# A change to a kernel

A Trainium2 kernel in raw Bass. Each change is traced through the code before it is run; then its result is given, and at the end why.

## The inputs

The reference program's inputs, by name, type and shape:

~~~text
x: float32 [8, 256, 128]
ctx_768: float32 [8, 512, 96]
mask_BxS2_bf1: bool [8, 512]
g_xattn: float32 [4]
g_ffn: float32 [4]
L0_xattn_Wq: float32 [128, 128]
L0_xattn_bq: float32 [128]
L0_xattn_Wk: float32 [96, 128]
L0_xattn_bk: float32 [128]
L0_xattn_Wv: float32 [96, 128]
L0_xattn_bv: float32 [128]
L0_xattn_Wo: float32 [128, 128]
L0_xattn_bo: float32 [128]
L0_ffn_W_exp: float32 [128, 512]
L0_ffn_b_exp: float32 [512]
L0_ffn_up_weights: float32 [9, 256, 2, 2]
L0_ffn_up_bias: float32 [512]
L0_ffn_down_weights: float32 [9, 256, 2, 2]
L0_ffn_W_con: float32 [512, 128]
L0_ffn_b_con: float32 [128]
L0_ffn_down_bias: float32 [128]
L1_xattn_Wq: float32 [128, 1024]
L1_xattn_Wk: float32 [96, 1024]
L1_xattn_Wv: float32 [96, 1024]
L1_xattn_Wo: float32 [1024, 128]
L1_xattn_bo: float32 [128]
L1_xattn_q_down: float32 [128, 32]
L1_xattn_q_up: float32 [32, 1024]
L1_xattn_q_alpha: float32 [1]
L1_xattn_k_down: float32 [96, 32]
L1_xattn_k_up: float32 [32, 1024]
L1_xattn_k_alpha: float32 [1]
L1_xattn_v_down: float32 [96, 32]
L1_xattn_v_up: float32 [32, 1024]
L1_xattn_v_alpha: float32 [1]
L1_xattn_o_down: float32 [1024, 32]
L1_xattn_o_up: float32 [32, 128]
L1_xattn_o_alpha: float32 [1]
L1_xattn_Wk_ipa: float32 [96, 1024]
L1_xattn_Wv_ipa: float32 [96, 1024]
L1_ffn_w_router: float32 [128, 8]
L1_ffn_w_up: float32 [7, 128, 512]
L1_ffn_w_gate: float32 [7, 128, 512]
L1_ffn_w_down: float32 [7, 512, 128]
L1_ffn_ws_up: float32 [128, 512]
L1_ffn_ws_gate: float32 [128, 512]
L1_ffn_ws_down: float32 [512, 128]
L2_xattn_Wq: float32 [128, 1024]
L2_xattn_Wk: float32 [96, 1024]
L2_xattn_Wv: float32 [96, 1024]
L2_xattn_Wo: float32 [1024, 128]
L2_xattn_bo: float32 [128]
L2_ffn_col_emb: float32 [16, 128]
L2_ffn_gate_w1: float32 [128, 64]
L2_ffn_gate_b1: float32 [64]
L2_ffn_gate_w2: float32 [64, 16]
L2_ffn_gate_b2: float32 [16]
L2_ffn_W_cols: float32 [16, 128, 32]
L2_ffn_b_cols: float32 [16, 32]
L2_ffn_proj_w: float32 [512, 128]
L2_ffn_proj_b: float32 [128]
L2_ffn_ln_g: float32 [128]
L2_ffn_ln_b: float32 [128]
L3_xattn_Wq: float32 [128, 128]
L3_xattn_Wk: float32 [96, 128]
L3_xattn_Wv: float32 [96, 128]
L3_xattn_Wo: float32 [128, 128]
L3_ffn_Wr: float32 [128, 8]
L3_ffn_br: float32 [8]
L3_ffn_W_up: float32 [4, 128, 341]
L3_ffn_b_up: float32 [4, 341]
L3_ffn_W_down: float32 [8, 341, 128]
L3_ffn_b_down: float32 [8, 128]
~~~

## The kernel

This version passes the check below. Parts that the changes do not touch are left out, as marked.

~~~python
from contextlib import ExitStack
import numpy as np
import concourse.bass as bass
from concourse import mybir
ALU = mybir.AluOpType
ACT = mybir.ActivationFunctionType
AXX = mybir.AxisListType.X
F32 = mybir.dt.float32
F16 = mybir.dt.float16
BF16 = mybir.dt.bfloat16
U8 = mybir.dt.uint8
U32 = mybir.dt.uint32
I32 = mybir.dt.int32
P = 128
B, SQ, D = 8, 256, 128
SK, DC = 512, 96
# ... lines 17 to 19 left out
HEADS = 16
HG = 4
# ... lines 22 to 27 left out
W_SCALE = 64.0
# ... lines 29 to 31 left out
def alloc(nc, ctx, name):
    def sb(n, shape, dt=F32):
        return ctx.enter_context(nc.sbuf_tensor(f"{name}_{n}", shape, dt))
    def ps(n, shape, dt=F32):
        return ctx.enter_context(nc.psum_tensor(f"{name}_{n}", shape, dt))
# ... lines 37 to 43 left out
def at_batch(ap, b):
    return ap[b] if isinstance(b, int) else ap[bass.ds(b, 1)].rearrange("a p n -> (a p) n")
LEAD = 10
STEPS = B * HEADS
# ... lines 48 to 55 stand in the diff
        self.shift_k = MASK_K if mask else 1.0
        self.turns = {}
        for key in self.bank_order():
            self.turns[key] = len(self.turns)
    def bank_uses(self, n):
        b, h = divmod(n, HEADS)
        out = []
        if h % 4 == 1 and 0 <= (n + 3) // HG < STEPS // HG:
            out.append(("MT", (n + 3) // HG))
# ... lines 65 to 71 left out
    def steps(self):
        return range(-LEAD, STEPS + 11)
# ... lines 74 to 80 left out
def narrow_attention(nc, sh, dram, res, const, folding=None):
    x_res, gates = res
    ident, identh, ones, eps, dense = const
    clip, mask = sh.clip, sh.mask
    rk = DC + 1 if sh.bias else DC
    with ExitStack() as ctx:
        sb, ps, sem = alloc(nc, ctx, sh.name)
# ... lines 88 to 93 left out
        stats, mv = sb("stats", [P, NT, 6]), sb("mv", [P, NT, 2])
        lnv, rstd = sb("lnv", [P, NT]), sb("rstd", [P, NT])
# ... lines 96 to 111 left out
        loaded, preset, stats_ready, rstd_ready = sem("loaded"), sem("preset"), sem("stats_ready"), sem("rstd_ready")
# ... lines 113 to 139 left out
        def _(sp):
# ... lines 141 to 144 left out
            def stack_k(p):
# ... lines 146 to 149 left out
                for s, part in enumerate((k_hi, k_lo, k_hi)):
                    sp.dma_start(rows[s], part[:, :]).then_inc(k_written, 16)
# ... lines 152 to 158 left out
            def stack_q(p):
# ... lines 160 to 163 left out
                for s, part in enumerate((q_hi, q_hi, q_lo)):
                    sp.dma_start(rows[s], part[:, :]).then_inc(q_written, 16)
# ... lines 166 to 170 left out
            for dst, src in loads:
                sp.dma_start(dst, src).then_inc(loaded, 16)
# ... lines 173 to 182 left out
        def _(pool):
            def normalise(p):
                if p >= 1:
                    full(pool, ("XT", p - 1))
                for t in range(QT):
                    at = p * QT + t
                    ins = pool.tensor_scalar(xn[:, t, :], x_res[:, at, :], mv[:, at, 0:1], rstd[:, at:at + 1],
                                             ALU.subtract, ALU.mult)
                ins.then_inc(xn_ready, 1)
            def split_max(k):
                raw, kept, out = neg_max[k % 4][:, :, :], kept_max[:, :, :], shift_parts[k % 2]
                first, second = (out[:, :, :, 25 + i].rearrange("p t h -> p h t") for i in range(2))
                pool.wait_ge(max_ready, HG * (k + 1))
# ... lines 196 to 199 left out
                if clip:
                    least, most = -CLAMP / sh.scale, (CLAMP - CLIP_ROOM) / sh.scale
                    pool.tensor_scalar(first, raw, least, most, ALU.max, ALU.min)
                    pool.tensor_scalar(kept, raw, least, most, ALU.max, ALU.min).then_inc(parts_step, 1)
                else:
                    pool.tensor_scalar(first, raw, 1.0 / sh.shift_k, None, ALU.mult)
# ... lines 206 to 212 stand in the diff
            pool.wait_ge(zeroed, 1)
            for v in vst:
                sums = v[:, :, :, 2 * sh.dh:2 * sh.dh + 2].rearrange("p c (s i j) w -> p (c s) i j w", s=2, i=2)
# ... lines 216 to 219 left out
            pool.wait_ge(rstd_ready, 2)
            normalise(0)
            normalise(1)
            for n in sh.steps():
                b, h = divmod(n, HEADS)
                if n % 4 == 3 and 0 <= (n + 5) // HG < STEPS // HG:
                    split_max((n + 5) // HG)
                if h == 12 and 2 <= b + 3 < B:
                    normalise(b + 3)
                if clip and 0 <= n < STEPS and not sh.dve_caps(n):
                    pool.wait_ge(exp_ready, 2 * n + 2)
                    pr = probs[n % PROBS][:, :, :]
# ... lines 232 to 243 stand in the diff
                full(act, key)
                name, p = key
                if name == "XT":
                    act.copy(xnT[:, :], bank[:, 0:SQ]).then_inc(bank_free, 1)
                elif name == "Q":
                    if p:
                        act.wait_ge(q_written, 48 * p)
                    act.activation(q_hi[:, :], bank[:, 0:SQ], ACT.Identity, bias=bq[:, 0:1]).then_inc(q_hi_ready, 1)
                elif name == "K":
                    if p:
                        act.wait_ge(k_written, 16 * k_writes * p)
                    act.copy(k_hi[:, :], bank[:, :]).then_inc(k_hi_ready, 1)
                elif name == "V":
                    if p >= 3:
                        act.wait_ge(pv_ready, NG * (p - 2))
                    dst = vst[p % 3][:, :, :, :].rearrange("p c (s i j) w -> p (c s) i j w", s=2, i=2)
                    src = bank[:, :].rearrange("p (c i j d) -> p c i j d", c=2 * KC, i=2, j=HG)
                    act.copy(dst[:, :, 0, :, 0:sh.dh], src[:, :, 0])
                    act.copy(dst[:, :, 1, :, sh.dh:2 * sh.dh], src[:, :, 1]).then_inc(bank_free, 1)
            act.wait_ge(stats_ready, 2)
            act.activation(lnv[:, :], mv[:, :, 1], ACT.Ln, bias=eps[:, 0:1]).then_inc(rstd_ready, 1)
            act.wait_ge(rstd_ready, 1)
            act.activation(rstd[:, :], lnv[:, :], ACT.Exp, scale=-0.5).then_inc(rstd_ready, 1)
# ... lines 267 to 271 left out
            for n in sh.steps():
# ... lines 273 to 278 left out
                if 0 <= n < STEPS:
                    if n >= PROBS:
                        act.wait_ge(pv_ready, (n - PROBS) // HG + 1)
                    for half in range(2):
                        act.wait_ge(st_ready, 2 * n + half + 1)
                        act.activation(probs[n % PROBS][:, 2 * half:2 * half + 2, :], st_ps[half][:, :, :], ACT.Exp,
                                       scale=sh.scale).then_inc(exp_ready, 1)
# ... lines 286 to 289 left out
        def _(pe):
# ... lines 291 to 354 left out
            def values(k, c):
                p, g = divmod(k, NG)
                s, i = divmod(g, 2)
                if c == 0:
                    if g == 0 and p:
                        pe.wait_ge(u_ready, p)
                    if g == 0:
                        been_read(pe, ("V", p))
                    if clip:
                        n_dve = dve_caps_upto(HG * (k + 1))
                        wait(pe, capped_dve, n_dve)
                        wait(pe, capped_pool, HG * (k + 1) - n_dve)
                    else:
                        pe.wait_ge(exp_ready, 2 * HG * (k + 1))
                for j in range(HG):
                    h = HG * g + j
                    ins = pe.matmul(u_ps[32 * j:32 * j + 32, s, :], vst[p % 3][:, c, h, :],
                                    probs[(HG * k + j) % PROBS][:, c, :], start=(i == 0 and c == 0),
                                    stop=(i == 1 and c == KC - 1), skip_group_check=True)
                if c == KC - 1:
                    ins.then_inc(pv_ready, 1)
            def keep_busy(r, count):
                for _ in range(count):
                    pe.matmul(row_ps[r % 2][:, 0, :], dense[:, 0:P], dense[:, :], start=True, stop=True)
            keep_busy(1, sh.opening_fill[0])
            pe.wait_ge(loaded, 16 * len(loads))
            pe.wait_ge(preset, 2)
            for key in sh.opening():
                use(key)
                keep_busy(1, sh.opening_fill[1])
            for n in sh.steps():
# ... lines 386 to 392 stand in the diff
                    if n + LEAD < STEPS:
                        row_scores(n + LEAD, half)
                    if 0 <= n < STEPS:
                        key_scores(n, half)
                if HG <= n < STEPS + HG:
                    values((n - HG) // HG, n % HG)
# ... lines 399 to 401 left out
        def _(dve):
            def take(key):
                full(dve, key)
                name, p = key
                if name == "Q":
                    dve.wait_ge(q_hi_ready, p + 1)
                    if p:
                        dve.wait_ge(q_written, 48 * p)
                    dve.scalar_tensor_tensor(q_lo[:, :], bank[:, 0:SQ], bq[:, 0:1], q_hi[:, :], ALU.add, ALU.subtract)\
                       .then_inc(bank_free, 1)
                elif name == "K":
                    dve.wait_ge(k_hi_ready, p + 1)
                    if p:
                        dve.wait_ge(k_written, 16 * k_writes * p)
                    dve.tensor_tensor(k_lo[:, :], bank[:, :], k_hi[:, :], ALU.subtract).then_inc(bank_free, 1)
                elif name == "MT":
                    u = p // NG
                    dst = qst[u % 3][:, p % NG, :]
                    dve.tensor_tensor(dst, bank[:, :].bitcast(F16)[:, 0:SQ], dst, ALU.add).then_inc(bank_free, 1)
                elif name == "S":
                    dve.reciprocal(r_sum[:, :], bank[:, 0:4 * HEADS]).then_inc(inverted, 1)
                    dve.wait_ge(inverted, p + 1)
                    dve.tensor_copy(r_rows[:, :, :, :].rearrange("p t s (h d) -> p (t s h) d", d=sh.dh),
                                    r_sum[:, :].unsqueeze(2).broadcast_to([P, 4 * HEADS, sh.dh])).then_inc(bank_free, 1)
                elif name == "R":
                    dve.tensor_tensor(attn[:, :, :], u_sb[:, :, :], bank[:, :].rearrange("p (s q) -> p s q", s=2),
                                      ALU.mult).then_inc(bank_free, 1)
                elif name == "OP":
                    x = x_res[:, p * QT:(p + 1) * QT, :]
                    dve.scalar_tensor_tensor(x, bank[:, 0:QT * D].rearrange("p (t n) -> p t n", t=QT),
                                             gates[:, sh.gate:sh.gate + 1], x, ALU.mult, ALU.add).then_inc(bank_free, 1)
            if sh.bias:
# ... lines 434 to 437 left out
            for part in shift_parts:
                ins = dve.memset(part[:, :, :, :], 0.0)
            ins.then_inc(preset, 1)
            for t in range(NT):
                ins = dve.bn_stats(stats[:, t, :], x_res[:, t, :])
            ins.then_inc(stats_ready, 1)
            dve.wait_ge(stats_ready, 1)
            for t in range(NT):
                ins = dve.bn_aggr(mv[:, t, :], stats[:, t, :])
            ins.then_inc(stats_ready, 1)
            dve.wait_ge(loaded, 16 * len(loads))
# ... lines 449 to 455 stand in the diff
                    if r % HG == 0 and r >= 4 * HG:
                        full(dve, ("MT", r // HG - 4))
                    dve.wait_ge(rows_ready, r + 1)
                    dve.tensor_reduce(neg_max[r // HG % 4][:, r % HG, :], row_ps[r % 2][:, :, :], AXX, ALU.max, negate=True)\
                       .then_inc(max_ready, 1)
                for key in sh.bank_uses(n):
                    if key[0] in ("Q", "K", "MT", "S", "R", "OP"):
                        take(key)
                if clip and 0 <= n < STEPS and sh.dve_caps(n):
                    dve.wait_ge(exp_ready, 2 * n + 2)
# ... lines 466 to 476 stand in the diff
R_SCALE = 2048.0
FOLDED = HEADS + 4
class Wide:
    def __init__(self, name, ipa, gate):
        self.name, self.ipa, self.gate = name, ipa, gate
        self.scale = 64 ** -0.5
        self.keys = SK - IPA if ipa else SK
        self.turns, self.hi_turns = {}, {}
        for n in self.steps():
            for key in self.mid_uses(n) + self.end_uses(n):
                self.turns[key] = len(self.turns)
                if key[0] in ("K", "Q", "XT"):
                    self.hi_turns[key] = len(self.hi_turns)
    def steps(self):
        return range(-8, LAST_PAIR + 7)
    def mid_uses(self, n):
        out = [("K", n + KEYS_LEAD)] if 0 <= n + KEYS_LEAD < LAST_PAIR else []
        if n % 2 and 0 <= n + 1 < LAST_PAIR:
            out.append(("MT", (n + 1) // 2))
        return out
    def end_uses(self, n):
        out = []
        if n % 2 == 0 and 0 <= n + KEYS_LEAD < LAST_PAIR:
            out.append(("Q", (n + KEYS_LEAD) // 2))
        v = (n // 2, 1) if n % 2 == 0 else ((n + 1) // 2, 0)
        if 0 <= v[0] < LAST_PAIR // 2:
            out.append(("V",) + v)
        b, at = divmod(n, PAIRS)
        if at == 0 and b + 1 < B:
            out.append(("XT", b + 1))
        if self.ipa and at == 3 and 0 <= b < B:
            out.append(("SI", b))
        if self.ipa and at == 1 and 0 <= b - 1 < B:
            out.append(("PT", b - 1))
        if at in (3, 4) and 0 <= b - 1 < B:
            out += [("R", b - 1, 2 * (at - 3)), ("R", b - 1, 2 * (at - 3) + 1)]
        if at == 6 and 0 <= b - 1 < B:
            out.append(("OP", b - 1))
        return out
def wide_attention(nc, sh, dram, res, const):
    x_res, gates = res
    ident, identh, ones, eps = const
    ipa = sh.ipa
    inner = HEADS * 64
    with ExitStack() as ctx:
        sb, ps, sem = alloc(nc, ctx, sh.name)
# ... lines 523 to 531 left out
        stats, mv = sb("stats", [P, NT, 6]), sb("mv", [P, NT, 2])
        lnv, rstd = sb("lnv", [P, NT]), sb("rstd", [P, NT])
# ... lines 534 to 544 left out
        folded = [sb(f"folded{i}", [P, SQ]) for i in range(FOLDED)]
# ... lines 546 to 567 left out
        loaded, preset, lora_ready, merged = sem("loaded"), sem("preset"), sem("lora_ready"), sem("merged")
# ... lines 569 to 571 left out
        stats_ready, rstd_ready, xn_ready = sem("stats_ready"), sem("rstd_ready"), sem("xn_ready")
# ... lines 573 to 607 left out
        def _(sp):
# ... lines 609 to 613 left out
            for dst, src in loads:
                sp.dma_start(dst, src).then_inc(loaded, 16)
# ... lines 616 to 626 left out
        def _(pool):
# ... lines 628 to 635 left out
            def add_up(h):
# ... lines 637 to 645 left out
                pool.tensor_tensor(folded[h % FOLDED][:, :], fold[:, 0, :], fold[:, 1, :], ALU.add).then_inc(folded_ready, 1)
# ... lines 647 to 672 left out
        def _(act):
            def take(key):
                name = key[0]
                if name in ("MT", "R", "OP", "SI"):
                    return
                full(act, key)
                bank, free = bank_of(key)
                if name == "XT":
                    if ipa:
                        act.copy(xnT[key[1] % 2][:, :], bank[:, 0:SQ])
                    act.copy(xnT_hi[:, :], bank[:, 0:SQ]).then_inc(hi_ready, 1)
                elif name == "K":
                    act.activation(k_hi[key[1] % 8][:, :], bank[:, :], ACT.Copy, scale=1.0 / W_SCALE).then_inc(hi_ready, 1)
                elif name == "Q":
                    act.activation(q_hi[key[1] % 4][:, :, :].rearrange("p m q -> p (m q)"), bank[:, :], ACT.Copy,
                                   scale=1.0 / W_SCALE).then_inc(hi_ready, 1)
                elif name == "V":
                    i = key[2]
                    act.activation(vst[key[1] % 3][:, 2 * i:2 * i + 2, :].rearrange("p c n -> p (c n)"), bank[:, :], ACT.Copy,
                                   scale=1.0 / W_SCALE).then_inc(free, 1)
                elif name == "PT":
                    act.copy(pt_ipa[:, :], bank[0:64, 0:SQ]).then_inc(free, 1)
            def exponentials(n, half):
# ... lines 696 to 700 left out
                for hh in range(2):
                    fill = 4 * n + 2 * half + hh
                    act.wait_ge(st_ready[hh], 2 * n + half + 1)
                    act.activation(probs[:, (2 * n + hh) % 8, 2 * half:2 * half + 2, :], st_ps[fill % 2][:, :, :], ACT.Exp,
                                   scale=sh.scale).then_inc(exp_ready, 1)
            act.wait_ge(stats_ready, 2)
            act.activation(lnv[:, :], mv[:, :, 1], ACT.Ln, bias=eps[:, 0:1]).then_inc(rstd_ready, 1)
            act.wait_ge(rstd_ready, 1)
            act.activation(rstd[:, :], lnv[:, :], ACT.Exp, scale=-0.5).then_inc(rstd_ready, 1)
            act.wait_ge(merged if ipa else loaded, 1 if ipa else 16 * len(loads))
            for pair, w, r in ((wk_pair, wk, DC), (wq_pair, wq, P), (wv_pair, wv, DC)):
                act.activation(pair[0][0:r, :], w[0:r, :], ACT.Copy, scale=W_SCALE).then_inc(split_hi, 1)
            for n in sh.steps():
# ... lines 714 to 733 left out
                if ipa and at == 5 and 0 <= b < B:
                    been_read(act, ("SI", b))
                    act.activation(e_ipa[:, :, :], s_ipa[:, :, :], ACT.Exp, scale=sh.scale).then_inc(ipa_exp, 1)
# ... lines 737 to 739 left out
        def _(pe):
# ... lines 741 to 841 left out
            def values(p):
                b = p // PAIRS
                pe.wait_ge(exp_ready, 4 * p + 4)
                wait(pe, u_ready, p)
                if p % PAIRS == 1:
                    wait(pe, sums_taken, b)
                if p % 2 == 0:
                    been_read(pe, ("V", p // 2, 0))
                    been_read(pe, ("V", p // 2, 1))
                for c in range(KC):
                    for hh in range(2):
                        at = 64 * (2 * (p % 2) + hh)
                        ins = pe.matmul(u_ps[64 * hh:64 * hh + 64, 0, :], vst[p // 2 % 3][:, c, at:at + 64],
                                        probs[:, (2 * p + hh) % 8, c, :], start=(c == 0), stop=(c == KC - 1),
                                        skip_group_check=True)
                ins.then_inc(pv_ready, 1)
# ... lines 858 to 865 left out
            pe.wait_ge(loaded, 16 * len(loads))
# ... lines 867 to 898 left out
            for n in sh.steps():
                b, at = divmod(n, PAIRS)
                r = n + ROWS_LEAD
                if 0 <= r < LAST_PAIR:
                    row_scores(r, 0)
                if 0 <= n < LAST_PAIR:
# ... lines 905 to 914 stand in the diff
                if 0 <= n < LAST_PAIR:
                    key_scores(n, 1)
                for key in sh.end_uses(n):
                    use(key)
        @block.vector
        def _(dve):
            def take(key):
# ... lines 922 to 930 left out
                elif name == "K":
# ... lines 932 to 943 left out
                elif name == "OP":
                    b = key[1]
                    x = x_res[:, b * QT:(b + 1) * QT, :]
                    dve.scalar_tensor_tensor(x, bank[:, 0:QT * D].rearrange("p (t n) -> p t n", t=QT),
                                             gates[:, sh.gate:sh.gate + 1], x, ALU.mult, ALU.add).then_inc(free, 1)
# ... lines 949 to 992 left out
            ins.then_inc(stats_ready, 1)
            dve.wait_ge(stats_ready, 1)
            for t in range(NT):
                ins = dve.bn_aggr(mv[:, t, :], stats[:, t, :])
            ins.then_inc(stats_ready, 1)
# ... lines 998 to 1001 left out
            dve.wait_ge(rstd_ready, 2)
            normalise(0)
            dve.wait_ge(loaded, 16 * len(loads))
# ... lines 1005 to 1037 left out
                dve.scalar_tensor_tensor(pair[1][0:r, :], w[0:r, :], W_SCALE, pair[0][0:r, :], ALU.mult, ALU.subtract)\
                   .then_inc(split_lo, 1)
            for n in sh.steps():
                b, at = divmod(n, PAIRS)
# ... lines 1042 to 1049 stand in the diff
                if ipa and at == 6 and 0 <= b < B:
                    small_softmax(b)
                if at == 1 and 1 <= b <= B:
                    invert(b - 1)
def layernorm_all(nc, name, x_res, xn, xnT, const, loads, later=()):
    ident, _, _, _, _, eps = const
    with ExitStack() as ctx:
        sb, ps, sem = alloc(nc, ctx, name + "n")
        stats, mv = sb("stats", [P, NT, 6]), sb("mv", [P, NT, 2])
        lnv, rstd = sb("lnv", [P, NT]), sb("rstd", [P, NT])
        turned = [ps(f"turned{i}", [P, 4, P]) for i in range(2)]
        loaded = sem("loaded")
        stats_ready = sem("stats_ready")
        rstd_ready = sem("rstd_ready")
# ... lines 1064 to 1066 left out
        with nc.Block() as block:
            @block.sync
            def _(sp):
                for dst, src in loads:
                    sp.dma_start(dst, src).then_inc(loaded, 16)
                for dst, src, arrived in later:
                    sp.dma_start(dst, src).then_inc(arrived, 16)
                if loads:
                    sp.wait_ge(loaded, 16 * len(loads))
            @block.vector
            def _(dve):
                for t in range(NT):
                    ins = dve.bn_stats(stats[:, t, :], x_res[:, t, :])
                ins.then_inc(stats_ready, 1)
                dve.wait_ge(stats_ready, 1)
                for t in range(NT):
                    ins = dve.bn_aggr(mv[:, t, :], stats[:, t, :])
                ins.then_inc(stats_ready, 1)
                dve.wait_ge(rstd_ready, 2)
                for t in range(NT):
                    ins = dve.tensor_scalar(xn[:, t, :], x_res[:, t, :], mv[:, t, 0:1], rstd[:, t:t + 1],
                                            ALU.subtract, ALU.mult)
                    if t % 4 == 3:
# ... lines 1090 to 1099 stand in the diff
                       .then_inc(xnT_ready, 1)
            @block.tensor
            def _(pe):
# ... lines 1103 to 1111 left out
def mlp(nc, name, x_res, xnT, ones, func, jobs, scale=1.0):
    split = isinstance(xnT, tuple)
    gated = jobs[0]["up"][0][1] is not None
    items = sum(len(j["up"]) for j in jobs)
    experts = sum(len(j["down"]) for j in jobs)
    dbufs = min(2, experts)
    with ExitStack() as ctx:
        sb, ps, sem = alloc(nc, ctx, name + "m")
# ... lines 1120 to 1130 left out
        with nc.Block() as block:
            @block.tensor
            def _(pe):
                def up(tb, n, k, item):
# ... lines 1135 to 1149 left out
                def down(job_i, job, d, m, t, hid_count):
                    ws, bias, _ = job["down"][d]
# ... lines 1152 to 1181 left out
            def _(act):
                if not gated:
                    act.sem_inc(hid_ready, 2)
                with act.Fori(0, NT // TT) as tb:
                    k = 0
                    for j, job in enumerate(jobs):
                        for c, (_, _, bias, width) in enumerate(job["up"]):
# ... lines 1189 to 1192 left out
                            else:
                                act.activation(hid[j % 2][c][0:width, :], up_ps[k % 2][0:width, :], func, bias=bias,
                                               scale=scale)\
# ... lines 1196 to 1233 left out
class Butterflies:
    hidden, stages = 512, 9
    matrix_ops, row_ops = 2 * 9 * 6, 9 * 6
    def __init__(self, nc, ctx, name, w):
        sb, _, sem = alloc(nc, ctx, name)
        hidden, stages = self.hidden, self.stages
        self.w = w
        self.w_exp, self.w_conT, self.b_exp = sb("w_exp", [P, hidden]), sb("w_conT", [P, hidden]), sb("b_exp", [1, hidden])
        self.up_bias, self.rows = sb("up_bias", [1, hidden]), sb("rows", [1, 2, D])
        self.up, self.down = sb("up", [P, stages, 1024]), sb("down", [P, stages, 1024])
        self.t = sb("t", [P, 4, hidden // 2])
        self.t_row = sb("t_row", [1, 4, hidden // 2])
        self.loaded = sem("loaded")
        self.matrix_step, self.row_step = sem("matrix_step"), sem("row_step")
    def load(self, act):
# ... lines 1249 to 1255 left out
        for dst, src in loads:
            act.dma_start(dst, src).then_inc(self.loaded, 16)
    def part(self, eng, done, y, t, w, stage, transposed, which, count):
        n = 2 ** stage
        v = y.rearrange("p (b a s) -> p b a s", a=2, s=n)
        wv = w.rearrange("p (b s o i) -> p b s o i", s=n, o=2, i=2)
        first, second = divmod(which, 2)
        part = [t[:, i, :].rearrange("p (b s) -> p b s", s=n) for i in range(4)]
        if which == 0 and count:
            eng.wait_ge(done, count)
        if which < 4:
            out, into = (second, first) if transposed else (first, second)
            ins = eng.tensor_tensor(part[which], v[:, :, second, :], wv[:, :, :, out, into], ALU.mult)
            if which == 3:
                ins.then_inc(done, 1)
            return
        if which == 4:
            eng.wait_ge(done, count + 1)
        ins = eng.tensor_tensor(v[:, :, second, :], part[2 * second], part[2 * second + 1], ALU.add)
        if which == 5:
            ins.then_inc(done, 1)
    def matrix_op(self, pool, k):
        k, which = divmod(k, 6)
        if (k, which) == (0, 0):
            pool.wait_ge(self.loaded, 16 * (6 + 2 * self.stages))
        n, con = divmod(k, 2)
        m = self.stages - 1 - n
        if con:
# ... lines 1284 to 1294 stand in the diff
        sb, ps, sem = alloc(nc, ctx, name)
        xn, xnT = sb("xn", [P, NT, D]), sb("xnT", [P, NT * P])
        w_con = sb("w_con", [P, 4, D])
        bias = sb("bias", [P, 4])
        layernorm_all(nc, name, x_res, xn, xnT, const, [])
        with ExitStack() as c2:
# ... lines 1301 to 1303 left out
            with nc.Block() as block:
                @block.vector
                def _(dve):
                    dve.wait_ge(turned_ready, 1)
                    dve.tensor_copy(w_con[:, :, :], turned[:, :, :])
                    dve.tensor_copy(bias[:, :], column[:, :])
# ... lines 1310 to 1323 left out
class Routed:
    def __init__(self):
        shared = [("shared", t) for t in range(NT)]
        self.jobs = shared[:AHEAD] + [("routed", i) for i in range(TILES)] + shared[AHEAD:]
        self.step_of = {job: s for s, job in enumerate(self.jobs)}
# ... lines 1329 to 1332 left out
def expert_ffn(nc, name, x_res, gates, const, io, w):
    ident, ones = const[0], const[4]
    hidden = 512
    sh = Routed()
    jobs, steps = sh.jobs, len(sh.jobs)
    with ExitStack() as ctx:
        sb, ps, sem = alloc(nc, ctx, name)
# ... lines 1340 to 1344 left out
        wr, iota, before = sb("wr", [P, 8]), sb("iota", [P, 8]), sb("before", [P, P])
# ... lines 1346 to 1357 left out
        with ExitStack() as c2:
# ... lines 1359 to 1369 left out
            up_ps, gate_ps = ([ps(f"{n}{i}", [P, hidden]) for i in range(2)] for n in ("up", "gate"))
# ... lines 1371 to 1386 left out
            with nc.Block() as block:
# ... lines 1388 to 1488 left out
                def _(act):
                    def split(n):
                        act.activation(wg_hi[:, n, :], wg[:, n, :], ACT.Copy, scale=W_SCALE)
                        act.activation(wu_hi[:, n, :], wu[:, n, :], ACT.Copy, scale=W_SCALE).then_inc(w_hi_ready, 1)
# ... lines 1493 to 1498 left out
                    act.activation(e[:, :, :], z[:, :, :], ACT.Exp).then_inc(e_ready, 1)
                    for s in range(steps + 1):
                        if s < steps:
# ... lines 1502 to 1504 left out
                            act.activation(sg[s % 2][:, :], gate_ps[s % 2][:, :], ACT.Silu, scale=1.0 / W_SCALE).then_inc(sg_ready, 1)
# ... lines 1506 to 1521 left out
                def _(dve):
                    def over_experts(a):
                        return a[:, :].unsqueeze(2).broadcast_to([P, NT, 8])
                    def split(n, k):
                        dve.wait_ge(w_hi_ready, k)
                        for src, hi, lo in ((wg, wg_hi, wg_lo), (wu, wu_hi, wu_lo)):
                            ins = dve.scalar_tensor_tensor(lo[:, n, :], src[:, n, :], W_SCALE, hi[:, n, :], ALU.mult, ALU.subtract)
                        ins.then_inc(w_ready, 1)
# ... lines 1530 to 1536 left out
                    def take(s):
                        kind, i = jobs[s]
                        dve.wait_ge(y_ready, s + 1)
                        if kind == "shared":
                            dve.scalar_tensor_tensor(x_res[:, i, :], y_ps, gates[:, 5:6], x_res[:, i, :],
                                                     ALU.mult, ALU.add).then_inc(y_taken, 1)
                        else:
                            dve.tensor_copy(ys[:, i, :], y_ps).then_inc(y_taken, 1)
# ... lines 1545 to 1591 left out
                    def weigh():
# ... lines 1593 to 1597 left out
                        dve.tensor_scalar(p_top[:, :], top[:, :], gates[:, 5:6], 2.0, ALU.mult, ALU.mult).then_inc(step, 1)
# ... lines 1599 to 1628 left out
def column_ffn(nc, name, x_res, gates, const, io, w):
    ident, _, _, _, ones, eps = const
    cols, neurons, gate_dim = 16, 32, 64
    hidden = cols * neurons
    with ExitStack() as ctx:
        sb, ps, sem = alloc(nc, ctx, name)
# ... lines 1635 to 1650 left out
        with ExitStack() as c2:
# ... lines 1652 to 1663 left out
            with nc.Block() as block:
# ... lines 1665 to 1684 left out
                def _(act):
# ... lines 1686 to 1695 left out
                    act.activation(e[:, :, :], z[:, :, :], ACT.Exp).then_inc(act_step, 1)
# ... lines 1697 to 1738 left out
        with ExitStack() as c2:
# ... lines 1740 to 1744 left out
            stats, mv = sb2("stats", [P, NT, 6]), sb2("mv", [P, NT, 2])
            lnv, rstd = sb2("lnv", [P, NT]), sb2("rstd", [P, NT])
# ... lines 1747 to 1756 left out
            step, rstd_ready = sem("step"), sem("rstd_ready")
            with nc.Block() as block:
                @block.tensor
                def _(pe):
                    def up(t, i):
# ... lines 1762 to 1790 left out
                def _(act):
# ... lines 1792 to 1804 left out
                    act.activation(lnv[:, :], mv[:, :, 1], ACT.Ln, bias=eps[:, 0:1]).then_inc(rstd_ready, 1)
                    act.wait_ge(rstd_ready, 1)
                    act.activation(rstd[:, :], lnv[:, :], ACT.Exp, scale=-0.5).then_inc(rstd_ready, 1)
                @block.vector
                def _(dve):
# ... lines 1810 to 1826 left out
                    for t in range(NT):
                        ins = dve.bn_aggr(mv[:, t, :], stats[:, t, :])
                    ins.then_inc(step, 1)
                    dve.wait_ge(rstd_ready, 2)
                    for t in range(NT):
                        ins = dve.tensor_scalar(yn[:, t, :], y[:, t, :], mv[:, t, 0:1], rstd[:, t:t + 1],
# ... lines 1833 to 1837 left out
                       .then_inc(step, 1)
                    dve.wait_ge(step, 4)
                    dve.tensor_tensor(yn[:, :, :], y[:, :, :], ln_b[:, :].unsqueeze(1).broadcast_to(every), ALU.add)\
                       .then_inc(step, 1)
                    dve.wait_ge(step, 5)
                    dve.scalar_tensor_tensor(x_res[:, :, :], yn[:, :, :], gates[:, 6:7], x_res[:, :, :], ALU.mult, ALU.add)
def choice_ffn(nc, name, x_res, gates, const, io, w):
    ident, _, _, _, ones, _ = const
    experts, groups, width = 8, 4, 341
    chosen = NT * P // experts
    rounds, tries = 10, 7
    spans = [(0, P), (P, P), (2 * P, width - 2 * P)]
    with ExitStack() as ctx:
        sb, ps, sem = alloc(nc, ctx, name)
        xn, xnT = sb("xn", [P, NT, D]), sb("xnT", [P, NT * P])
        wr, br = sb("wr", [P, experts]), sb("br", [P, experts])
# ... lines 1854 to 1856 left out
        same, before, masks = sb("same", [P, P]), sb("before", [P, P]), sb("masks", [P, rounds * tries], U32)
        slot_no, token_no = sb("slot_no", [P, P], F16), sb("token_no", [P, NT], F16)
        pos_T = sb("pos_T", [P, NT, experts])
        facts, halves = sb("facts", [P, NT, experts, 3], F16), sb("halves", [P, NT, experts, 2, 3], F16)
        second = sb("second", [P, NT, experts])
        halves_ready = sem("halves_ready")
        loaded, wu_loaded, wd_loaded = sem("loaded"), sem("wu_loaded"), sem("wd_loaded")
# ... lines 1864 to 1873 left out
        with ExitStack() as c2:
            sb2, ps, sem = alloc(nc, c2, name + "r")
            logits, turned = ps("logits", [P, NT, experts]), ps("turned", [P, P])
            count_ps, back_ps = ps("count", [P, 4]), ps("back", [P, P])
# ... lines 1878 to 1893 left out
            with nc.Block() as block:
                @block.sync
                def _(sp):
                    sp.dma_start(io["xn_rows"].rearrange("(t p) d -> p t d", p=P), xn[:, :, :]).then_inc(rows_stored, 16)
                    sp.dma_start(rows.rearrange("(t p) d -> p t d", p=P), x_res[:, :, :]).then_inc(out_stored, 16)
                @block.gpsimd
                def _(pool):
                    pool.wait_ge(loaded, 16 * 7)
# ... lines 1902 to 1904 left out
                    pool.tensor_scalar(share[:, :, :], probs[:, :, :], gates[:, 7:8], None, ALU.mult).then_inc(share_step, 1)
                    pool.wait_ge(share_step, 2)
                    pool.tensor_copy(facts[:, :, :, 1], share[:, :, :]).then_inc(share_step, 1)
# ... lines 1908 to 1910 left out
                def _(pe):
                    pe.wait_ge(loaded, 16 * 7)
# ... lines 1913 to 1928 left out
                def _(act):
                    act.wait_ge(wu_loaded, 16)
                    act.activation(wu_hi[:, :, :], wu[:, :, :], ACT.Copy, scale=W_SCALE).then_inc(hi_ready, 1)
                    act.wait_ge(step, 2)
                    act.activation(e[:, :, :], z[:, :, :], ACT.Exp).then_inc(e_ready, 1)
                @block.vector
                def _(dve):
                    def over(a):
                        return a[:, :].unsqueeze(2).broadcast_to([P, NT, experts])
                    dve.wait_ge(loaded, 16 * 7)
# ... lines 1939 to 1997 left out
        with ExitStack() as c2:
            sb2, ps, sem = alloc(nc, c2, name + "c")
            picks = [sb2(f"picks{i}", [P, NT, P], F16) for i in range(3)]
            token, share = sb2("token", [P, experts, 2], U32), sb2("share", [P, experts, 2])
            xg, ys = sb2("xg", [P, groups, 4, D]), sb2("ys", [P, groups, 4, D])
            xg_hi, xg_lo = ([sb2(f"xg_{part}{i}", [P, 512], F16) for i in range(2)] for part in ("hi", "lo"))
            mid = [[sb2(f"mid{i}_{c}", [P, 512]) for c in range(3)] for i in range(2)]
            facts_ps = [ps(f"facts{i}", [P, 2, 3]) for i in range(2)]
            xT_ps, y_ps = ps("xT_ps", [P, 4, P]), [ps(f"y{i}", [P, D]) for i in range(2)]
            up_ps = [ps(f"up{i}", [P, 512]) for i in range(2)]
            picks_ready, facts_ready, tokens_ready = sem("picks_ready"), sem("facts_ready"), sem("tokens_ready")
            got = [sem(f"got{g}") for g in range(groups)]
            xT_ready, hi_ready, lo_ready = sem("xT_ready"), sem("hi_ready"), sem("lo_ready")
            up_ready, mid_ready = sem("up_ready"), sem("mid_ready")
            y_ready, ys_ready, added = sem("y_ready"), sem("ys_ready"), sem("added")
            warm = sb2("warm", [1, 1])
            with nc.Block() as block:
                @block.gpsimd
                def _(pool):
# ... lines 2017 to 2030 left out
                    pool.tensor_tensor(halves[:, :, :, 1, :], facts[:, :, :, :],
                                       second[:, :, :].unsqueeze(3).broadcast_to([P, NT, experts, 3]), ALU.mult).then_inc(halves_ready, 1)
                    pool.wait_ge(halves_ready, 1)
                    pool.tensor_tensor(halves[:, :, :, 0, :], facts[:, :, :, :], halves[:, :, :, 1, :], ALU.subtract)\
# ... lines 2035 to 2042 left out
                        add_up(e - 4)
                    for e in range(4, experts):
                        add_up(e)
                    pool.wait_ge(added, 32 * experts)
                @block.tensor
                def _(pe):
                    def find(e):
                        pe.wait_ge(picks_ready, e + 1)
                        if e >= 2:
                            pe.wait_ge(tokens_ready, e - 1)
                        if e == 0:
                            pe.wait_ge(halves_ready, 2)
                        for t in range(NT):
                            ins = pe.matmul(facts_ps[e % 2][:, :, :].rearrange("p i n -> p (i n)"), picks[e % 3][:, t, :],
# ... lines 2057 to 2065 left out
                    def up(g):
# ... lines 2067 to 2107 left out
                def _(act):
# ... lines 2109 to 2113 left out
                    def hidden_values(g):
                        for c, (_, n) in enumerate(spans):
# ... lines 2116 to 2119 left out
                            act.activation(mid[g % 2][c][0:n, :], up_ps[k % 2][0:n, :], ACT.Silu, bias=bu[0:n, c, g:g + 1],
                                           scale=1.0 / W_SCALE).then_inc(mid_ready, 1)
# ... lines 2122 to 2129 left out
                def _(dve):
                    def pick(e):
                        if e == 0:
                            dve.wait_ge(loaded, 16 * 7)
# ... lines 2134 to 2138 left out
                    def keep(e):
                        dve.wait_ge(facts_ready, e + 1)
                        dve.tensor_copy(token[:, e, :], facts_ps[e % 2][:, :, 0])
                        dve.reduce_sum(share[:, e, :], facts_ps[e % 2][:, :, 1:3], AXX).then_inc(tokens_ready, 1)
# ... lines 2143 to 2169 left out
def program(nc, io, layers):
    SEMAPHORES.clear()
    with ExitStack() as ctx:
        sb, ps, sem = alloc(nc, ctx, "top")
        x_res = sb("x_res", [P, NT, D])
        gates = sb("gates", [P, 8])
# ... lines 2176 to 2178 left out
        cvec, eps = sb("cvec", [P, 2]), sb("eps", [P, 1])
        mask_in, mask_f = sb("mask_in", [B, SK], U8), sb("mask_f", [B, SK])
        mask_h = sb("mask_h", [B, SK], F16)
        dense = sb("dense", [P, SK], F16)
        zeros = sb("zeros", [P, D])
        loaded, ready, stored = sem("loaded"), sem("ready"), sem("stored")
        mask_rows = io["scratch_mask"]
        zeroed, slots_cleared = sem("zeroed"), sem("slots_cleared")
        io = io | {"slots_cleared": slots_cleared}
        with nc.Block() as block:
            @block.sync
            def _(sp):
                for dst, src in ((x_res[:, :, :], io["x"].rearrange("b (t p) d -> p (b t) d", p=P)),
# ... lines 2192 to 2196 left out
                    sp.dma_start(dst, src).then_inc(loaded, 16)
# ... lines 2198 to 2210 left out
            def _(act):
                act.wait_ge(loaded, 7 * 16)
                act.activation(gates[:, :], gates_in[:, :], ACT.Tanh).then_inc(ready, 1)
            @block.vector
            def _(dve):
# ... lines 2216 to 2218 left out
                dve.memset(eps[:, :], EPS)
                dve.wait_ge(loaded, 7 * 16)
# ... lines 2221 to 2224 left out
        const = (ident, identb, cvec, bsel, ones, eps)
        def weights(prefix, names):
            return {n: io[f"{prefix}_{n}"] for n in names}
        def narrow_io(layer):
            return weights(f"{layer}_xattn", "Wq Wk Wv Wo_rows".split()) | {
                "ctxT": io["ctxT"], "sel": io["c_sel"], "k_scr": io[f"scratch_{layer}x_k"],
                "q_scr": io[f"scratch_{layer}x_q"]}
        wide_io = {"ctxT": io["ctxT"], "sel_sum": io["c_sel_sum"], "sel_r": io["c_sel_r"]}
        with ExitStack() as c2:
            folding = Butterflies(nc, c2, "L0w", weights("L0_ffn", "W_exp b_exp up_weights up_bias down_weights W_conT b_con "
# ... lines 2235 to 2241 stand in the diff
                butterfly_ffn(nc, "L0f", x_res, gates, const, folding)
        if 2 in layers:
            wide_attention(nc, Wide("L1x", ipa=True, gate=1),
                           wide_io | {"tail": io["c_tail_ipa"], "g_scr": io["scratch_g"]}
                           | weights("L1_xattn", "Wq Wk Wv Wo bo q_downT q_up q_alpha k_downT k_up k_alpha v_downT v_up "
                                     "v_alpha o_downT o_up o_alpha Wk_ipa Wv_ipa".split()),
                           (x_res, gates), (ident, identh, ones, eps))
        if 3 in layers:
            expert_ffn(nc, "L1f", x_res, gates, const, io,
                       weights("L1_ffn", "w_router w_up w_gate w_down ws_up ws_gate ws_down".split()))
# ... lines 2252 to 2254 left out
        if 4 in layers:
            wide_attention(nc, Wide("L2x", ipa=False, gate=2),
                           wide_io | {"tail": io["c_tail"]} | weights("L2_xattn", "Wq Wk Wv Wo bo".split()),
                           (x_res, gates), (ident, identh, ones, eps))
        if 5 in layers:
            column_ffn(nc, "L2f", x_res, gates, const, io, weights("L2_ffn", "col_emb gate_w1 gate_b1 gate_w2 gate_b2 W_cols "
# ... lines 2261 to 2267 stand in the diff
                       weights("L3_ffn", "Wr br W_up b_upT W_down b_down".split()))
def constants():
    row = np.arange(P)
    ctx_tail = {}
    for n, hidden in (("", 0), ("_ipa", IPA)):
        ctx_tail[n] = np.zeros((2, 64, SK), np.float16)
        ctx_tail[n][:, 0:2] = SHIFT_K
        ctx_tail[n][:, 2, SK - hidden:] = HIDE_KEY
        ctx_tail[n] = ctx_tail[n].reshape(P, SK)
# ... lines 2277 to 2285 left out
    for j in range(HG):
# ... lines 2287 to 2328 left out
    io = {n: nc.dram_tensor(f"in_{n}", a.shape, mybir.dt.from_np(a.dtype), kind="ExternalInput").ap()
          for n, a in arrays.items()}
# ... lines 2331 to 2342 left out
~~~

## The check

Each version is built for the chip and then run in the instruction-level simulator with its race detector on. The run must end, and the outputs must be finite and agree with the reference within bounds. A version can fail by a data race, a semaphore race, a deadlock, NaN or inf, wrong values, a read of memory that it has not written, or a refusal by the build. The simulator fills memory that was never written with NaN and refuses most reads of bytes that still belong to an earlier tile. The race detector takes semaphore waits and drains, with what follows from them, as order. Queue order serves between TensorE's matmuls and transposes, except in the row-tile case below; on another engine it does not order a compute instruction's write after an earlier compute instruction's read, whatever the distance. It also counts as data races, when nothing orders them, two engines on one PSUM bank and 32-partition quadrant, reads included; two matmuls from different row tiles of one tiling mode into one bank and quadrant; and two Pool instructions in which different Q7 cores both read or both write the same 16 partitions, the cores being counted from each operand's start partition. A wait on an engine's compute instruction covers its earlier compute instructions. Most reads of SBUF or PSUM bytes last written under another tensor's name are refused, padding included.

## Change 1, to the kernel above

~~~diff
--- before.py
+++ after.py
@@ -48,8 +48,8 @@
 PROBS = 8
 CLIP_ROOM = 75.0
 class Narrow:
-    def __init__(self, name, clip, bias, mask, out_bias, gate, opening_fill, step_fill):
-        self.opening_fill, self.step_fill = opening_fill, step_fill
+    def __init__(self, name, clip, bias, mask, out_bias, gate, opening_fill, lead_fill, step_fill):
+        self.opening_fill, self.lead_fill, self.step_fill = opening_fill, lead_fill, step_fill
         self.name, self.clip, self.bias, self.mask, self.out_bias, self.gate = name, clip, bias, mask, out_bias, gate
         self.dh = D // HEADS
         self.scale = self.dh ** -0.5
@@ -206,7 +206,7 @@
                     pool.tensor_scalar(kept, raw, 1.0 / sh.shift_k, None, ALU.mult).then_inc(parts_step, 1)
                 pool.wait_ge(parts_step, k + 1)
                 pool.tensor_tensor(second, kept, first, ALU.subtract).then_inc(parts_ready, 1)
-            folded = 0
+            folded = rows_done = 0
             for v in vst:
                 ins = pool.memset(v[:, :, :, :], 0.0)
             ins.then_inc(zeroed, 1)
@@ -232,12 +232,15 @@
                     pool.tensor_scalar(pr, pr, float(np.exp(np.float32(-CLIP_ROOM))), 1.0, ALU.max, ALU.min)\
                         .then_inc(capped_pool, 1)
                 if folding and n >= HEADS:
-                    for _ in range(2 if n % 3 == 0 else 1):
+                    for _ in range(1 if n % 3 == 0 else 2):
                         if folded < folding.matrix_ops:
                             folding.matrix_op(pool, folded)
                             folded += 1
+                        elif rows_done < folding.row_ops:
+                            folding.row_op(pool, rows_done)
+                            rows_done += 1
             if folding:
-                assert folded == folding.matrix_ops
+                assert folded == folding.matrix_ops and rows_done == folding.row_ops
         @block.scalar
         def _(act):
             def take(key):
@@ -386,7 +389,7 @@
                 b, h = divmod(n, HEADS)
                 if n + LEAD >= 2:
                     pe.wait_ge(max_ready, min(n + LEAD - 1, STEPS))
-                keep_busy(n + LEAD, sh.step_fill if n < STEPS else 0)
+                keep_busy(n + LEAD, sh.lead_fill if n < HG else sh.step_fill if n < STEPS else 0)
                 if 0 <= n < STEPS and h % HG == 0:
                     been_read(pe, ("MT", n // HG))
                 for half in range(2):
@@ -449,7 +452,6 @@
             for key in sh.opening():
                 if key[0] in ("Q", "K"):
                     take(key)
-            rows_done = 0
             for n in sh.steps():
                 r = n + LEAD
                 if r < STEPS:
@@ -466,11 +468,6 @@
                     pr = probs[n % PROBS][:, :, :]
                     dve.tensor_scalar(pr, pr, float(np.exp(np.float32(-CLIP_ROOM))), 1.0, ALU.max, ALU.min)\
                        .then_inc(capped_dve, 1)
-                if folding and n >= HEADS and rows_done < folding.row_ops:
-                    folding.row_op(dve, rows_done)
-                    rows_done += 1
-            if folding:
-                assert rows_done == folding.row_ops
 PAIRS = HEADS // 2
 ROWS_LEAD, KEYS_LEAD = 4, 6
 LAST_PAIR = B * PAIRS
@@ -905,10 +902,10 @@
                     key_scores(n, 0)
                 for key in sh.mid_uses(n):
                     use(key)
+                if 0 <= n - 1 < LAST_PAIR:
+                    values(n - 1)
                 if 0 <= r < LAST_PAIR:
                     row_scores(r, 1)
-                if 0 <= n - 1 < LAST_PAIR:
-                    values(n - 1)
                 if at == 1 and 1 <= b <= B:
                     pe.wait_ge(u_ready, n - 1)
                     sums_of(b - 1)
@@ -1042,8 +1039,11 @@
                 r = n + ROWS_LEAD
                 if 0 <= r < LAST_PAIR:
                     row_max(r, 0)
+                for key in sh.mid_uses(n):
+                    take(key)
+                if 0 <= r < LAST_PAIR:
                     row_max(r, 1)
-                for key in sh.mid_uses(n) + sh.end_uses(n):
+                for key in sh.end_uses(n):
                     take(key)
                 if at == 6 and 1 <= b + 2 < B:
                     normalise(b + 2)
@@ -1090,10 +1090,6 @@
                         ins.then_inc(xn_ready, 1)
             @block.scalar
             def _(act):
-                act.wait_ge(stats_ready, 2)
-                act.activation(lnv[:, :], mv[:, :, 1], ACT.Ln, bias=eps[:, 0:1]).then_inc(rstd_ready, 1)
-                act.wait_ge(rstd_ready, 1)
-                act.activation(rstd[:, :], lnv[:, :], ACT.Exp, scale=-0.5).then_inc(rstd_ready, 1)
                 for k in range(NT // 4):
                     act.wait_ge(turned_ready, k + 1)
                     act.copy(xnT[:, k * 512:(k + 1) * 512], turned[k % 2][:, :, :].rearrange("p t n -> p (t n)"))\
@@ -1284,11 +1280,11 @@
             self.part(pool, self.matrix_step, self.w_conT[:, :], self.t, self.down[:, m, :], m, True, which, 2 * k)
         else:
             self.part(pool, self.matrix_step, self.w_exp[:, :], self.t, self.up[:, n, :], n, False, which, 2 * k)
-    def row_op(self, dve, k):
+    def row_op(self, pool, k):
         n, which = divmod(k, 6)
         if (n, which) == (0, 0):
-            dve.wait_ge(self.loaded, 16 * (6 + 2 * self.stages))
-        self.part(dve, self.row_step, self.b_exp[:, :], self.t_row, self.up[0:1, n, :], n, False, which, 2 * n)
+            pool.wait_ge(self.loaded, 16 * (6 + 2 * self.stages))
+        self.part(pool, self.row_step, self.b_exp[:, :], self.t_row, self.up[0:1, n, :], n, False, which, 2 * n)
 def butterfly_ffn(nc, name, x_res, gates, const, ready):
     ident, _, _, _, ones, _ = const
     with ExitStack() as ctx:
@@ -2235,7 +2231,7 @@
                                                          "down_bias".split()))
             if 0 in layers:
                 narrow_attention(nc, Narrow("L0x", clip=True, bias=True, mask=False, out_bias=True, gate=0,
-                                             opening_fill=(24, 6), step_fill=2),
+                                             opening_fill=(24, 6), lead_fill=2, step_fill=2),
                                  narrow_io("L0") | weights("L0_xattn", "bq bk bv bo".split()), (x_res, gates),
                                  (ident, identh, ones, eps, dense), folding)
             if 1 in layers:
@@ -2261,7 +2257,7 @@
                                                                    "b_cols proj_w proj_b ln_g ln_b".split()))
         if 6 in layers:
             narrow_attention(nc, Narrow("L3x", clip=False, bias=False, mask=True, out_bias=False, gate=3,
-                                         opening_fill=(24, 6), step_fill=1),
+                                         opening_fill=(24, 6), lead_fill=3, step_fill=1),
                              narrow_io("L3") | {"mask_rows": mask_rows}, (x_res, gates), (ident, identh, ones, eps, dense))
         if 7 in layers:
             choice_ffn(nc, "L3f", x_res, gates, const, io,
~~~

### Trace

1. The hunks, in order.
 - `Narrow.__init__` gains `lead_fill`; both printed constructions pass it.
 - Pool in `narrow_attention`: `rows_done` starts at 0 there, the slot count per step flips to 1 or 2, and `folding.row_op(pool, ...)` follows the matrix ops. It touches `t_row`, `b_exp`, `up[0:1]` and `row_step`.
 - PE: the `keep_busy` count is `lead_fill` while n < 4.
 - DVE in `narrow_attention`: the `rows_done` variable, row ops and assertion go.
 - `wide_attention` PE: `values(n - 1)` moves ahead of `row_scores(r, 1)`.
 - `wide_attention` DVE: the mid takes move between `row_max(r, 0)` and `row_max(r, 1)`.
 - `layernorm_all` scalar block: two waits and two activations go (`lnv`, `rstd`, two increments of `rstd_ready`).
 - `row_op` takes the Pool engine.
 - Calls: `lead_fill=2` and `lead_fill=3`.

2. Does the new quota of folding ops finish? `steps()` is range(-10, 139). Ops run for n from 16 to 138, which is 123 steps. Multiples of 3 are 18 to 138, 41 of them, giving 41 slots; the other 82 give 164. The total is 205. Needed are 2*9*6 = 108 matrix ops and 54 row ops, 162 together. The assertion `folded == folding.matrix_ops and rows_done == folding.row_ops` holds at build time.

3. Are the row ops ordered on Pool? For k = 0, `row_op` waits `loaded` at 16*(6+18) = 384, the same value as the first matrix op, so it is met already. `which` 0 to 3 write four slices of `t_row`; 3 increments `row_step` to 1. `which == 4` waits `count + 1` = 1, then 4 and 5 write halves of `b_exp`; 5 increments to 2. At k = 6, count is 2 and `eng.wait_ge(done, count)` waits 2. The last stage n = 8 waits 16 and 17 and ends at 18. A wait on an engine's compute instruction covers its earlier compute instructions, so each read follows its writes, and each rewrite of `t_row` follows its readers.

4. Is the operand legal and the core split safe? The operands are SBUF, one partition, fp32 `tensor_tensor`, which GpSimd runs. All operands start at partition 0, so only one core's partitions are used. Neighbouring matrix ops use `t`, `w_exp`, `w_conT`, while row ops use `t_row` and `b_exp`; `up` is only read by both. No bytes are written by one and touched by the other. Could the move create a wait cycle? Row ops wait only on `loaded` and on Pool's own `row_step`, so Pool is only slowed.

5. Do the extra fills collide? `keep_busy(n + LEAD, sh.lead_fill if n < HG ...)` writes `row_ps[r % 2]`, the same bank as before, after `pe.wait_ge(max_ready, min(n + LEAD - 1, STEPS))`. At n = -10, n + LEAD = 0 and no wait applies; the bank has had no reader. At n = -8, r = 2, the wait is for 1, meaning row 0's reduce from bank 0 is done. At n = 3, r = 13, the wait is 12, so row 11, the last reader of bank 1, is finished. At n = 138 the count stays 0. Only the repeat count changed, and the matmuls have `start=True`; the row scores that follow are issued on the same TensorE queue.

6. Does the reorder in `wide_attention` close a cycle? PE at step n now runs row_scores(r, 0), key_scores(n, 0), mid uses, values(n-1), row_scores(r, 1), key_scores(n, 1), end uses. DVE runs row_max(r, 0), mid takes, row_max(r, 1), end takes. The two orders match. At n = 0: K fill 6 is used, values are skipped, and row_scores(4, 1) follows. At n = 1: `pe.wait_ge(exp_ready, 4 * p + 4)` with p = 0 is 4, and the exponentials of pair 0 need key_scores(0, 0) and key_scores(0, 1), both in step 0. `wait(pe, u_ready, p)` asks 0. At n = 20, values(19) needs 80 exponentials, all of pairs up to 19, whose scores were issued by step 19. At n = 64, values(63) needs 256 and rows are past 64, so `row_scores` is skipped. The MT mid use at odd n is for pairs n+1 and n+2, while row maxima reach n+3 by the previous step, so moving it ahead of row_max(r, 1) withholds nothing it needs as far as printed. The bodies of `row_scores`, `row_max`, `use` and Pool's part are left out, so bank waits inside them cannot be checked here.

7. Next, `layernorm_all`. The removed lines were `act.wait_ge(stats_ready, 2)`, the Ln into `lnv` with `.then_inc(rstd_ready, 1)`, `act.wait_ge(rstd_ready, 1)`, and the Exp into `rstd` with `.then_inc(rstd_ready, 1)`. Who now writes `rstd` or raises `rstd_ready`? The vector block is printed in full: bn_stats, `stats_ready` to 1, wait 1, bn_aggr, `stats_ready` to 2, then `dve.wait_ge(rstd_ready, 2)`. That wait stays. The sync block increments only `loaded` and `arrived`. The scalar block after the change waits `turned_ready` and increments `xnT_ready`. `rstd_ready = sem("rstd_ready")` is created locally, so the like-named ones elsewhere are other semaphores.

8. Could the tensor block supply the increments? Lines 1103 to 1111 are left out, but the diff does not touch them. They must turn `xn` into `turned`, and `xn` is written only after the DVE wait. TensorE writes PSUM only, so it cannot form `rstd` in SBUF. Lines 1064 to 1066 are left out too; they stand before the block, also unchanged. In the passing code the wait value 2 is reached by exactly the two removed increments.

9. Following the waits: `rstd_ready` stays at 0 and DVE stops at `dve.wait_ge(rstd_ready, 2)`. `xn_ready` is never raised, so PE has no transposes to do and `turned_ready` stays at 0. ACT stops at `act.wait_ge(turned_ready, 1)`. The function is called at once from `butterfly_ffn`: `layernorm_all(nc, name, x_res, xn, xnT, const, [])`, and the block never ends. The read of the unwritten `rstd` sits behind the wait and is never reached.

10. Weighing: the folding move, the fills and the wide reorder close on the printed lines. The certain fault is the removed pair of increments of `rstd_ready` with its wait of 2 left in place, met on every schedule at the first layernorm of a feed-forward layer. The unwritten `rstd` ranks behind, since its reader cannot start. The forecast is that the run never ends.

Verdict before the run: it deadlocks (chance of passing: 3 in 100).

### Result

The version deadlocked.

~~~text
DeadlockException: Deadlock detected!
simulate(): machine quiescent with 37 timeline(s) still parked — deadlock:
  core 0 I-4831: parked on SemWait { wait: SyncWait { sync_type: semaphore, id: 137, ant_name: Some("L0fn_rstd_ready"), wait_mode: sem_ge_imm, wait_value: Some(2), wait_reg: None }, receive_overhead_ns: 7 }
  core 0 I-4850: parked on SemWait { wait: SyncWait { sync_type: semaphore, id: 139, ant_name: Some("L0fn_turned_ready"), wait_mode: sem_ge_imm, wait_value: Some(1), wait_reg: None }, receive_overhead_ns: 8 }
[cut]
~~~

## Trying a fix

Steps 7 to 9 found it. The message parks one instruction on `L0fn_rstd_ready` at wait value 2, the DVE wait in `layernorm_all`, and another on `L0fn_turned_ready` at 1, the ACT wait; the rest is cut. Both removed activations and their waits must return.

~~~diff
--- before.py
+++ after.py
@@ -1091,4 +1091,8 @@
             @block.scalar
             def _(act):
+                act.wait_ge(stats_ready, 2)
+                act.activation(lnv[:, :], mv[:, :, 1], ACT.Ln, bias=eps[:, 0:1]).then_inc(rstd_ready, 1)
+                act.wait_ge(rstd_ready, 1)
+                act.activation(rstd[:, :], lnv[:, :], ACT.Exp, scale=-0.5).then_inc(rstd_ready, 1)
                 for k in range(NT // 4):
                     act.wait_ge(turned_ready, k + 1)
~~~

The four lines again write `lnv` and `rstd` and bring `rstd_ready` to 2, so DVE can normalise and raise `xn_ready`, and the transposes follow. No allocation or count changes. The remaining risk is a fault that the deadlock hid: the reordered `values(n - 1)` and mid takes in `wide_attention` run only after this layer, and their bank waits rest partly on left-out lines. The printed orders of PE and DVE match, which makes a pass likely. Chance of passing: 88 in 100.

The patched version passed the check.

The pass confirms that, with the four lines back, `layernorm_all` gets past its wait and the run ends with outputs within bounds; it was not run on a chip. The patch cures the fault. It gives up only the deletion in that scalar block. The folding move, the fills and the `wide_attention` reorder passed together, and none of them was tested alone.

## Why change 1 failed

The deciding rule comes from the code: a semaphore wait for at least 2 ends only when increments bring the count to 2, and removing a producer does not lower the value that its consumer asks for. Before the change, the Ln and the Exp supplied one increment each, the first behind `act.wait_ge(stats_ready, 2)`, the second behind `act.wait_ge(rstd_ready, 1)`. Dropping the DVE wait instead would have let it read an unwritten `rstd`.

A chip would be harmed too. The Trainium skill's page on debugging hangs names an unsatisfiable semaphore wait as a cause of kernel hangs; the execute would time out (not run).

The trace in hindsight. The forecast was right. Steps 7 to 9 decided it, and they hold. Recounted: 41 + 164 = 205 slots against 108 + 54 = 162 ops, `row_step` ending at 18, and 80 and 256 exponentials.

Step 6 left the bodies of `row_scores`, `row_max` and `use` unchecked. Step 8 inferred what the unprinted tensor block cannot do, and the deadlock agrees with it. The patched version keeps the folding move to Pool, `lead_fill` and the wide reorder, so those doubts close for the simulator only. The unwritten `rstd`, ranked behind, is gone as well, because the Exp is back.

To carry over. When a change removes a block of instructions from one engine, list every semaphore increment and buffer write in it, and look on every engine for waits that still count on those increments at the old value and for reads of those buffers.
